# A change to a kernel

A Trainium2 kernel in raw Bass. Each change is traced through the code before it is run; then its result is given, and at the end why.

## The inputs

From the reference program:

~~~python
kernel_name = 'mk_adj_preln_d4_adj_r2_dc1f47'
~~~

The reference program's inputs, by name, type and shape:

~~~text
x: float32 [16, 512, 256]
adj: float32 [16, 512, 512]
L0_gnn_W1: float32 [512, 256]
L0_gnn_b1: float32 [512]
L0_gnn_gamma: float32 [512]
L0_gnn_beta: float32 [512]
L0_gnn_W2: float32 [256, 512]
L0_gnn_b2: float32 [256]
L1_gnn_Wv: float32 [256, 256]
L1_gnn_bv: float32 [256]
L1_gnn_aw: float32 [512, 1]
L1_gnn_ab: float32 [1]
L1_gnn_Wk: float32 [3, 256, 256]
L1_gnn_bk: float32 [3, 256]
L2_gnn_Wp: float32 [8, 256, 32]
L2_gnn_bp: float32 [8, 32]
L2_gnn_C: float32 [8, 32, 32]
L3_gnn_kernel: float32 [256, 256]
~~~

## The kernel

This version passes the check below. Parts that the changes do not touch are left out, as marked.

~~~python
from contextlib import ExitStack
import concourse.bass as bass
from concourse import mybir
F32 = mybir.dt.float32
F32R = mybir.dt.float32r
ALU = mybir.AluOpType
ACT = mybir.ActivationFunctionType
P = 128
EPS = 1e-5
SLOPE = 0.2
class Signal:
    def __init__(self, sem, per, step=1):
        self.sem, self.per, self.step = sem, per, step
    def after(self, b, k, ago=0):
        return b * (self.per * self.step) + (k - ago * self.per) * self.step
class Chain(Signal):
    def begin(self):
        self.n = 0
# ... lines 19 to 23 left out
def seen(b, ago):
    return not (isinstance(b, int) and b < ago)
def graph_layers(nc, x, adj, adjT, W1T, b1, gamma, beta, W2T, b2, WvT, bv, aw, ab, Wk, bk, Wp, bp, CT, K3, out):
    G, N, D = x.shape
# ... lines 28 to 30 left out
    HEADS = 2 * 4
    KH = D // HEADS
    UNITS = 2 * NT
    assert NT == 4 and DT == 2 and KH == 32 and DH == 512
    with ExitStack() as ctx:
        def sb(name, shape, dt=F32):
            return ctx.enter_context(nc.sbuf_tensor(name, shape, dt))
        def sem(name):
            return ctx.enter_context(nc.semaphore(name))
        x_in = sb("x_in", [P, NT, D])
        xf = sb("xf", [P, NT, D])
        adj_n = sb("adj_n", [P, NT, N])
        rows = sb("rows", [P, NT, N])
        wrow = sb("wrow", [P, N])
        inc_n = sb("inc_n", [P, NT, N], F32R)
        inc_t = sb("inc_t", [P, NT, N], F32R)
        hf = sb("hf", [P, NT, D])
        m1 = sb("m1", [P, 2, NT, D], F32R)
        m2 = sb("m2", [P, 2, NT * D], F32R)
        uz = sb("uz", [P, 2, 2 * N], F32R)
        at = sb("at", [P, NT, N])
        xb = sb("xb", [P, NT, D])
        hb = sb("hb", [P, NT, D])
        xp_n = sb("xp_n", [P, NT, D])
        xp_s = sb("xp_s", [P, 2, 2 * N], F32R)
        xc_s = sb("xc_s", [P, 2, 2 * N], F32R)
# ... lines 57 to 62 stand in the diff
        wk = sb("wk", [P, 2, DT, 2 * D], F32R)
        wq = sb("wq", [P, 2, DT, D + 2], F32R)
        v1 = sb("v1", [P, 2, DT, P], F32R)
# ... lines 66 to 85 left out
        bns_f = sb("bns_f", [P, NT, 6])
        mean_f = sb("mean_f", [P, 3, NT])
        tmp_f = sb("tmp_f", [P, 2, NT])
        var_f = sb("var_f", [P, 3, NT])
        rstd_f = sb("rstd_f", [P, 3, NT])
        bns_b = sb("bns_b", [P, NT, 6])
        mean_b = sb("mean_b", [P, 2, NT])
        tmp_b = sb("tmp_b", [P, 2, NT])
        var_b = sb("var_b", [P, 2, NT])
        rstd_b = sb("rstd_b", [P, 2, NT])
        msum = sb("msum", [P, NT])
        mask = sb("mask", [P, NT])
        ring_f = [ctx.enter_context(nc.psum_tensor(f"ring_f{i}", [P, N], F32)) for i in range(3)]
        ring_b = [ctx.enter_context(nc.psum_tensor(f"ring_b{i}", [P, 2, N], F32)) for i in range(2)]
        pv_acc = ctx.enter_context(nc.psum_tensor("pv_acc", [P, N], F32))
        T_M, T_U, T_CONV, T_ZT, T_XW, T_M2, T_Y, T_HT, T_SJ, T_Q, T_TT, T_R, T_X2 = (
            0, 2, 4, 8, 12, 14, 16, 18, 20, 21, 25, 29, 31)
        FRONT_TILES = 33
        H_M, H_U, H_ZT, H_XW, H_M2, H_HT, H_Q, H_TT, H_R = 0, 2, 4, 8, 10, 12, 14, 18, 22
        B_HT, B_XP, B_XC, B_XN, B_S, B_OT, B_TT, B_O = 0, 1, 2, 3, 4, 20, 21, 22
        BACK_TILES = 23
        def drained_at(tile):
            return tile + 1 if tile < T_SJ else tile
        def back_drained_at(tile):
            return {B_HT: 1, B_XC: 2, B_OT: 19, B_TT: 20}.get(tile, tile - B_S + 3)
        x_loaded = Signal(sem("x_loaded"), 1, 16)
        adj_loaded = Signal(sem("adj_loaded"), 1, 16)
        adjt_loaded = Signal(sem("adjt_loaded"), 1, 16)
        wrow_loaded = Signal(sem("wrow_loaded"), 1, 16)
        at_loaded = Signal(sem("at_loaded"), 1, 16)
        stk_p_loaded = Signal(sem("stk_p_loaded"), 16, 16)
        stk_c_loaded = Signal(sem("stk_c_loaded"), 16, 16)
        stored = Signal(sem("stored"), 1, 16)
        inc_made = Signal(sem("inc_made"), 2)
        var_made = Signal(sem("var_made"), 3)
        normed = Signal(sem("normed"), 2)
        h_hi_made = Signal(sem("h_hi_made"), 1)
        z_made = Signal(sem("z_made"), NT)
        si_made = Signal(sem("si_made"), NT)
        leaky_made = Signal(sem("leaky_made"), NT)
        trans_made = Signal(sem("trans_made"), NT)
# ... lines 127 to 132 stand in the diff
        dve_f = Chain(sem("dve_f"), 17)
        dve_b = Chain(sem("dve_b"), 6)
        h_made = Signal(sem("h_made"), 2)
# ... lines 136 to 141 left out
        hi_b_made = Signal(sem("hi_b_made"), 3)
        copied_b = Signal(sem("copied_b"), 3)
        tanh_made = Signal(sem("tanh_made"), 2 * UNITS)
        xh_copied = Signal(sem("xh_copied"), 2)
        rstd_made = Signal(sem("rstd_made"), 3)
        h_lo_made = Signal(sem("h_lo_made"), 1)
        xh_sum = Signal(sem("xh_sum"), 2)
        rstd_b_made = Signal(sem("rstd_b_made"), 2)
        xp_lo_made = Signal(sem("xp_lo_made"), 1)
        y_made = Signal(sem("y_made"), 1)
        full = Signal(sem("full"), FRONT_TILES)
        full_b = Signal(sem("full_b"), BACK_TILES)
        pv_made = Signal(sem("pv_made"), UNITS)
        par_loaded = sem("par_loaded")
        const_made = sem("const_made")
        set_dve = sem("set_dve")
        set_pe = sem("set_pe")
        PARAM_LOADS = 20
# ... lines 160 to 211 stand in the diff
            def load_x(b):
                sp.dma_start(x_in[:], nat(x[b])).then_inc(x_loaded.sem, 16)
            def load_adj(b):
                sp.dma_start(adj_n[:], nat(adj[b])).then_inc(adj_loaded.sem, 16)
            def load_wrow(b):
                sp.dma_start(wrow[:], adj[b][0:1, :].broadcast_to([P, N])).then_inc(wrow_loaded.sem, 16)
            def load_adjt(b):
                sp.dma_start(rows[:], nat(adjT[b])).then_inc(adjt_loaded.sem, 16)
            def load_at(b):
                sp.dma_start(at[:], nat(adjT[b])).then_inc(at_loaded.sem, 16)
# ... lines 222 to 230 left out
            with nc.allow_non_contiguous_dma(reason="parameter vectors as columns, once"):
# ... lines 232 to 244 left out
                    (ct[:], CT.rearrange("t p n -> p t n")),
                    (xh_t[0:64, 0, 0:256], bk[0:1, :].broadcast_to([64, D])),
                    (xh_t[0:64, 0, 256:512], bk[1:2, :].broadcast_to([64, D])),
# ... lines 248 to 308 stand in the diff
            pool.memset(ident[:], 0.0).then_inc(const_made, 1)
            pool.memset(mhalf[:], -0.5).then_inc(const_made, 1)
            pool.wait_ge(const_made, 2)
# ... lines 312 to 350 stand in the diff
                act.wait_ge(full.sem, full.after(b, tile + 1))
                src = ring_f[tile % 3]
                if scale is None:
                    act.activation(dst, src[:], ACT.Copy).then_inc(hi_made.sem, 1)
            def hi_scaled(b, k, tile, dst_tile, dst_of):
                act.wait_ge(full.sem, full.after(b, tile + 1))
                for i in range(2):
                    t = 2 * k + i
# ... lines 359 to 371 stand in the diff
            def f_conv1(b):
                for i in range(NT):
                    act.wait_ge(drained.sem, drained.after(b, drained_at(T_CONV + i)))
                    act.activation(rows[:, i], rows[:, i], ACT.Relu).then_inc(relu_made.sem, 1)
            def f_zT(b):
                for k in range(HT_):
                    hi(b, H_ZT + k, T_ZT + k, uz[:].rearrange("p a n -> p (a n)")[:, k * N:(k + 1) * N])
            def f_xw(b):
                for k in range(2):
                    hi(b, H_XW + k, T_XW + k, m1[:, 0, 2 * k:2 * k + 2].rearrange("p t d -> p (t d)"))
            def f_m2(b):
                for k in range(2):
                    hi_scaled(b, k, T_M2 + k, None, lambda t: m2[:, 0, t * D:(t + 1) * D])
            def f_hT(b):
                for c in range(2):
                    hi(b, H_HT + c, T_HT + c, uz[:, 0, c * N:(c + 1) * N])
            def f_q(b):
                act.wait_ge(full.sem, full.after(b, T_SJ + 1))
                act.activation(wrow[:], ring_f[T_SJ % 3][:], ACT.Copy).then_inc(sj_copied.sem, 1)
                for i in range(NT):
# ... lines 392 to 403 stand in the diff
            def f_tt(b):
                for j in range(NT):
                    hi(b, H_TT + j, T_TT + j, inc_n[:, j])
            def f_r(b):
                for k in range(2):
                    hi(b, H_R + k, T_R + k, m2[:, 0, k * 2 * D:(k + 1) * 2 * D])
            pair = lambda tile: ring_b[tile % 2]
            def k_norm2(b):
                act.wait_ge(normed_b.sem, normed_b.after(b, 1, ago=1))
                act.activation(hb[:], hb[:], ACT.Relu).then_inc(h_b_made.sem, 1)
            def k_hT(b):
                act.wait_ge(full_b.sem, full_b.after(b, B_HT + 1, ago=1))
                act.activation(stk_c[:, 0:2], pair(B_HT)[:], ACT.Copy).then_inc(hi_b_made.sem, 1)
            def k_xp(b):
                act.wait_ge(full_b.sem, full_b.after(b, B_XP + 1, ago=1))
# ... lines 419 to 422 left out
            def k_xc(b):
# ... lines 424 to 432 left out
            def k_unit(b, u):
                for half in range(2):
                    act.wait_ge(drained_b.sem, drained_b.after(b, back_drained_at(B_S + 2 * u + half), ago=1))
                    v = att[:, u % 2, 2 * half:2 * half + 2]
                    act.activation(v, v, ACT.Tanh).then_inc(tanh_made.sem, 1)
                if u == 4:
                    xh_copy(b, 0)
            def k_outT(b):
                xh_copy(b, 1)
            def k_norm3(b):
                act.wait_ge(normed_b.sem, normed_b.after(b, 2, ago=1))
                for i in range(NT):
                    ins = act.activation(hb[:, i], hb[:, i], ACT.Relu, accum_out=msum[:, i:i + 1])
                ins.then_inc(h_b_made.sem, 1)
            def k_ax(b):
                act.wait_ge(full_b.sem, full_b.after(b, B_TT + 1, ago=1))
                act.activation(stk_c[:, 0:2], pair(B_TT)[:], ACT.Copy).then_inc(hi_b_made.sem, 1)
            def k_out(b):
# ... lines 451 to 468 stand in the diff
            def step(ins, now=False):
                n_set[0] += 1
                ins.then_inc(set_dve, 1)
                if now:
                    dve.wait_ge(set_dve, n_set[0])
            stage, stage2 = att[:].rearrange("p a h n -> p (a h n)"), hb[:].rearrange("p t d -> p (t d)")
            ones, aw1_bc, bet_bc = xp_n[:, 0, 0:P], xp_n[:, 0, P:2 * P], xp_n[:, 1]
            step(dve.memset(ones, 1.0), now=True)
# ... lines 477 to 523 left out
            def stats(chain, b, ago, src, width, bns, mean, var, tmp, ready, given=None):
                if given is None:
                    for i in range(NT):
                        given = dve.bn_stats(bns[:, i], src[:, i])
                chain.link(given)
                here(chain, b, ago)
                dve.tensor_tensor(mean, bns[:, :, 1], bns[:, :, 4], ALU.add)
                dve.tensor_tensor(tmp[:, 0], bns[:, :, 1], bns[:, :, 4], ALU.subtract)
                chain.link(dve.tensor_tensor(tmp[:, 1], bns[:, :, 2], bns[:, :, 5], ALU.add))
                here(chain, b, ago)
                dve.tensor_scalar(mean, mean, 0.5, None, ALU.mult)
                dve.tensor_tensor(tmp[:, 0], tmp[:, 0], tmp[:, 0], ALU.mult)
                chain.link(dve.tensor_scalar(tmp[:, 1], tmp[:, 1], 1.0 / width, EPS, ALU.mult, ALU.add))
                here(chain, b, ago)
                dve.scalar_tensor_tensor(var, tmp[:, 0], 0.25, tmp[:, 1], ALU.mult, ALU.add)\
                   .then_inc(ready.sem, 1)
            def lo(b, k, tile, dst, hi_part):
                dve.wait_ge(hi_made.sem, hi_made.after(b, k + 1))
                dve.tensor_tensor(dst, ring_f[tile % 3][:], hi_part.bitcast(F32), ALU.subtract)\
                   .then_inc(drained.sem, 1)
            def lo_scaled(b, k, h, tile, dst_of, hi_of):
                dve.wait_ge(hi_made.sem, hi_made.after(b, h + 1))
                for i in range(2):
                    t = 2 * k + i
# ... lines 548 to 566 stand in the diff
                dve_f.link(dve.reciprocal(be[:], cnt[:]))
            def f_dn(b):
                dve.wait_ge(wrow_loaded.sem, wrow_loaded.after(b, 1))
                for i in range(NT):
                    ins = dve.scalar_tensor_tensor(rows[:, i], adj_n[:, i], 0.0, wrow[:], ALU.not_equal, ALU.mult,
                                                   accum_out=dsum[:, i:i + 1])
                dve_f.link(ins)
                here(dve_f, b)
                dve_f.link(dve.tensor_scalar(dmax[:], dsum[:], 1e-37, None, ALU.max))
                here(dve_f, b)
# ... lines 577 to 599 stand in the diff
                def node_stats(i):
                    dve.wait_ge(relu_made.sem, relu_made.after(b, i + 1))
                    return dve.bn_stats(bns_f[:, i], rows[:, i])
                for i in range(NT):
                    tile = T_CONV + i
                    dve.wait_ge(full.sem, full.after(b, tile + 1))
                    dve.scalar_tensor_tensor(rows[:, i], ring_f[tile % 3][:], dn[:, i:i + 1], b1_bc[:], ALU.mult,
                                             ALU.add).then_inc(drained.sem, 1)
# ... lines 608 to 610 left out
            def f_zT(b):
                dve.wait_ge(rstd_made.sem, rstd_made.after(b, 2))
                for i in range(NT):
                    dve.tensor_scalar(rows[:, i], rows[:, i], mean_f[:, 1, i:i + 1], rstd_f[:, 1, i:i + 1],
                                      ALU.subtract, ALU.mult).then_inc(z_made.sem, 1)
# ... lines 616 to 618 left out
            def f_xw(b):
# ... lines 620 to 622 left out
            def f_m2(b):
# ... lines 624 to 638 left out
            def f_norm1(b):
                dve.wait_ge(rstd_made.sem, rstd_made.after(b, 3))
                for i in range(NT):
                    ins = dve.tensor_scalar(hf[:, i], xf[:, i], mean_f[:, 2, i:i + 1], rstd_f[:, 2, i:i + 1],
                                            ALU.subtract, ALU.mult)
                ins.then_inc(normed.sem, 1)
            def f_hT(b):
                for c in range(2):
                    lo(b, H_HT + c, T_HT + c, uz[:, 1, c * N:(c + 1) * N], uz[:, 0, c * N:(c + 1) * N])
            def f_q(b):
                for i in range(NT):
                    tile = T_Q + i
                    dve.wait_ge(hi_made.sem, hi_made.after(b, H_Q + i + 1))
                    dve.tensor_scalar(si[:, i:i + 1], ring_f[tile % 3][:, D:D + 1], cst, None, ALU.add)\
# ... lines 653 to 663 stand in the diff
                                                   accum_out=rs[:, i:i + 1])
                dve_f.link(ins)
                here(dve_f, b)
# ... lines 667 to 672 stand in the diff
                       .then_inc(trans_made.sem, 1)
                dve_f.end()
            def f_tt(b):
                for j in range(NT):
                    lo(b, H_TT + j, T_TT + j, inc_t[:, j], inc_n[:, j])
            def f_r(b):
                for k in range(2):
# ... lines 680 to 708 stand in the diff
                   .then_inc(drained_b.sem, 1)
            def k_xp(b):
                if seen(b, 2):
                    dve.wait_ge(stk_p_loaded.sem, stk_p_loaded.after(b, 16, ago=2))
                dve.wait_ge(copied_b.sem, copied_b.after(b, 1, ago=1))
                dve.tensor_copy(xp_s[:, 0], att[:, 0, 0:2].rearrange("p t n -> p (t n)")).then_inc(xp_hi_made.sem, 1)
            def k_xc(b):
                dve.wait_ge(hi_b_made.sem, hi_b_made.after(b, 2, ago=1))
                dve.tensor_tensor(xc_s[:, 1], pair(B_XC)[:].rearrange("p t n -> p (t n)"), xc_s[:, 0].bitcast(F32),
                                  ALU.subtract).then_inc(drained_b.sem, 1)
            def k_unit(b, u):
                t = u % NT
                if u == 0:
# ... lines 722 to 727 stand in the diff
                    tile = B_S + 2 * u + half
                    dve.wait_ge(full_b.sem, full_b.after(b, tile + 1, ago=1))
                    dve.tensor_tensor(att[:, u % 2, 2 * half:2 * half + 2], pair(tile)[:],
# ... lines 731 to 736 stand in the diff
                    ins = dve.scalar_tensor_tensor(v, pair(B_OT)[:, g].rearrange("p (t d) -> p t d", t=NT), 0.0, v,
                                                   ALU.max, ALU.add)
                ins.then_inc(drained_b.sem, 1)
                dve.wait_ge(drained_b.sem, drained_b.after(b, back_drained_at(B_OT), ago=1))
# ... lines 741 to 761 stand in the diff
                for n, (lhsT, rhs) in enumerate(pairs):
                    ins = pe.matmul(dst, lhsT, rhs, start=(n == 0), stop=(n == len(pairs) - 1),
                                    skip_group_check=True)
                return ins
            def three(lh, ll, rh, rl):
                return [(lh, rh), (lh, rl), (ll, rh)]
            stage, stage2 = att[:].rearrange("p a h n -> p (a h n)"), hb[:].rearrange("p t d -> p (t d)")
# ... lines 769 to 780 left out
            products(ring_b[0][:, 0, 0:2], [(ones, bva)]).then_inc(set_pe, 1)
            pe.wait_ge(set_dve, SET_DONE)
            def bank(b, tile):
# ... lines 784 to 790 left out
                return ring_f[tile % 3]
            def bank_b(b, tile):
                before, ago = (tile - 2, 1) if tile >= 2 else ({0: B_O, 1: B_TT}[tile], 2)
                if before in (B_XP, B_XN, B_O):
                    if seen(b, ago):
                        pe.wait_ge(copied_b.sem, copied_b.after(b, {B_XP: 1, B_XN: 2, B_O: 3}[before], ago=ago))
                else:
                    if seen(b, ago):
# ... lines 799 to 819 stand in the diff
                for i in range(NT):
                    ps = bank(b, T_CONV + i)
# ... lines 822 to 825 left out
                    products(ps[:], pairs).then_inc(full.sem, 1)
            def f_zT(b):
                pe.wait_ge(z_made.sem, z_made.after(b, NT))
                for k in range(HT_):
                    ps = bank(b, T_ZT + k)
                    for i in range(NT):
                        ins = pe.transpose(ps[:, i * P:(i + 1) * P], rows[:, i, k * P:(k + 1) * P], ident[:])
                    ins.then_inc(full.sem, 1)
            def f_xw(b):
                pe.wait_ge(drained.sem, drained.after(b, drained_at(T_ZT + 3)))
                zh, zl = (a[:].rearrange("p a n -> p (a n)") for a in (uz, m2))
                for q in range(2):
                    ps = bank(b, T_XW + q)
# ... lines 839 to 955 left out
            def k_unit(b, u):
                g, t = divmod(u, NT)
                if u == 0:
                    pe.wait_ge(stk_p_loaded.sem, stk_p_loaded.after(b, 16, ago=1))
                    pe.wait_ge(stk_c_loaded.sem, stk_c_loaded.after(b, 16, ago=1))
                for half in range(2):
                    ps = bank_b(b, B_S + 2 * u + half)
                    for k in range(2):
                        h = 4 * g + 2 * half + k
                        ins = products(ps[:, k], [(stk_p[:, h, t * P:(t + 1) * P], stk_c[:, h])])
                    ins.then_inc(full_b.sem, 1)
                if u:
                    attend(b, u - 1)
            def k_outT(b):
                attend(b, UNITS - 1)
                ps = bank_b(b, B_OT)
# ... lines 972 to 975 left out
                ins.then_inc(full_b.sem, 1)
            def k_ax(b):
                pe.wait_ge(h_b_made.sem, h_b_made.after(b, 2, ago=1))
                ps = bank_b(b, B_TT)
                for c in range(DT):
                    ins = products(ps[:, c], [(hb[:, t, c * P:(c + 1) * P], at[:, t]) for t in range(NT)])
                ins.then_inc(full_b.sem, 1)
            def k_out(b):
                pe.wait_ge(drained_b.sem, drained_b.after(b, back_drained_at(B_TT), ago=1))
                ps = bank_b(b, B_O)
                for i in range(NT):
                    pairs = []
                    for c in range(DT):
                        v = slice(i * P, (i + 1) * P)
# ... lines 990 to 1002 stand in the diff
    from concourse.bass_utils import run_bass_kernel_spmd
    a = {k: np.asarray(v) for k, v in inputs.items()}
# ... lines 1005 to 1030 left out
~~~

## The check

Each version is built for the chip and then run in the instruction-level simulator with its race detector on. The run must end, and the outputs must be finite and agree with the reference within bounds. A version can fail by a data race, a semaphore race, a deadlock, NaN or inf, wrong values, a read of memory that it has not written, or a refusal by the build. The simulator fills memory that was never written with NaN and refuses most reads of bytes that still belong to an earlier tile.

## Change 1, to the kernel above

~~~diff
--- before.py
+++ after.py
@@ -57,6 +57,7 @@
         stk_p = sb("stk_p", [P, HEADS, N], F32R)
         stk_c = sb("stk_c", [P, HEADS, N], F32R)
         att = sb("att", [P, 2, 4, N])
+        y_part = att[:, 1, 0:2].rearrange("p t (u d) -> p (t u) d", d=D)
         xh_t = sb("xh_t", [P, 2, N])
         w1 = sb("w1", [P, 2, DT, DH], F32R)
         w2 = sb("w2", [P, 2, HT_, D], F32R)
@@ -127,6 +128,7 @@
         drained = Signal(sem("drained"), FRONT_TILES - 1)
         var_b_made = Signal(sem("var_b_made"), 2)
         normed_b = Signal(sem("normed_b"), 2)
+        x_kept = Signal(sem("x_kept"), 1)
         xp_hi_made = Signal(sem("xp_hi_made"), 1)
         mask_made = Signal(sem("mask_made"), 1)
         drained_b = Signal(sem("drained_b"), 20)
@@ -160,52 +162,14 @@
         SET_DONE = 50
         BE_LINK = 5
         block = ctx.enter_context(nc.Block())
-        def run_steps(front, back):
-            f = front if front else (lambda step: None)
-            k = back if back else (lambda step: None)
-            f("prep")
-            k("stats2")
-            f("norm0")
-            k("norm2")
-            k("hT")
-            f("m")
-            k("xp")
-            f("u")
-            k("xc")
-            f("conv1")
-            k("unit0")
-            f("zT")
-            k("unit1")
-            f("xw")
-            k("unit2")
-            f("m2")
-            k("unit3")
-            f("y")
-            k("unit4")
-            f("norm1")
-            k("unit5")
-            f("hT")
-            f("q")
-            k("unit6")
-            f("alpha")
-            k("unit7")
-            f("tt")
-            k("outT")
-            f("r")
-            k("norm3")
-            k("ax")
-            k("out")
-            f("x2")
-        def program(engine, front_steps, back_steps):
-            def front(b):
-                return lambda step: front_steps[step](b) if step in front_steps else None
-            def back(b):
-                return lambda step: back_steps[step](b) if step in back_steps else None
-            run_steps(front(0), None)
-            run_steps(front(1), back(1))
-            with engine.Fori(2, G) as b:
-                run_steps(front(b), back(b))
-            run_steps(None, back(G))
+        def all_turns(engine, turn):
+            turn(-1, front=False, back=False)
+            turn(0, back=False)
+            turn(1)
+            with engine.Fori(2, G - 1) as b:
+                turn(b)
+            turn(G - 1, ahead=False)
+            turn(G, front=False, ahead=False)
         @block.sync
         def _(sp):
             nat = lambda a: a.rearrange("(t p) n -> p t n", p=P)
@@ -248,61 +212,46 @@
                 ):
                     sp.dma_start(dst, src).then_inc(par_loaded, 16)
                 sp.dma_start(xh_t[0:64, 1, 0:256], bk[2:3, :].broadcast_to([64, D])).then_inc(par_loaded, 16)
-            def prefetch(b):
-                def x_next():
+            def stack(b, dst, src, part, group, loaded):
+                for h in range(4):
+                    sp.dma_start(
+                        dst[32 * group:32 * group + 32, h:HEADS:4, :].bitcast(F32),
+                        src[32 * h:32 * h + 32, part, :].rearrange("p (t n) -> p t n", t=2).bitcast(F32),
+                    ).then_inc(loaded.sem, 16)
+            def stacks(b):
+                if seen(b, 2):
+                    sp.wait_ge(full_b.sem, full_b.after(b, B_S + 2 * UNITS, ago=2))
+                sp.wait_ge(xp_hi_made.sem, xp_hi_made.after(b, 1, ago=1))
+                stack(b, stk_p, xp_s, 0, 0, stk_p_loaded)
+                stack(b, stk_p, xp_s, 0, 2, stk_p_loaded)
+                sp.wait_ge(xp_lo_made.sem, xp_lo_made.after(b, 1, ago=1))
+                stack(b, stk_p, xp_s, 1, 1, stk_p_loaded)
+                stack(b, stk_p, xp_s, 1, 3, stk_p_loaded)
+                sp.wait_ge(hi_b_made.sem, hi_b_made.after(b, 2, ago=1))
+                stack(b, stk_c, xc_s, 0, 0, stk_c_loaded)
+                stack(b, stk_c, xc_s, 0, 1, stk_c_loaded)
+                sp.wait_ge(drained_b.sem, drained_b.after(b, back_drained_at(B_XC), ago=1))
+                stack(b, stk_c, xc_s, 1, 2, stk_c_loaded)
+                stack(b, stk_c, xc_s, 1, 3, stk_c_loaded)
+            def turn(b, front=True, back=True, ahead=True):
+                if back:
+                    stacks(b)
+                if front and ahead:
                     sp.wait_ge(xh_sum.sem, xh_sum.after(b, 1))
                     load_x(b + 1)
-                def wrow_adj_next():
                     sp.wait_ge(leaky_made.sem, leaky_made.after(b, NT))
                     load_wrow(b + 1)
                     sp.wait_ge(trans_made.sem, trans_made.after(b, NT))
                     load_adj(b + 1)
-                def adjt_next():
                     sp.wait_ge(full.sem, full.after(b, T_TT + NT))
                     load_adjt(b + 1)
-                return {"conv1": x_next, "tt": wrow_adj_next, "r": adjt_next}
-            def stacks(b):
-                def place(dst, src, part, group, sig):
-                    for h in range(4):
-                        sp.dma_start(
-                            dst[32 * group:32 * group + 32, h:HEADS:4, :].bitcast(F32),
-                            src[32 * h:32 * h + 32, part, :].rearrange("p (t n) -> p t n", t=2).bitcast(F32),
-                        ).then_inc(sig.sem, 16)
-                if seen(b, 2):
-                    sp.wait_ge(full_b.sem, full_b.after(b, B_S + 2 * UNITS, ago=2))
-                sp.wait_ge(xp_hi_made.sem, xp_hi_made.after(b, 1, ago=1))
-                place(stk_p, xp_s, 0, 0, stk_p_loaded)
-                place(stk_p, xp_s, 0, 2, stk_p_loaded)
-                sp.wait_ge(xp_lo_made.sem, xp_lo_made.after(b, 1, ago=1))
-                place(stk_p, xp_s, 1, 1, stk_p_loaded)
-                place(stk_p, xp_s, 1, 3, stk_p_loaded)
-                sp.wait_ge(hi_b_made.sem, hi_b_made.after(b, 2, ago=1))
-                place(stk_c, xc_s, 0, 0, stk_c_loaded)
-                place(stk_c, xc_s, 0, 1, stk_c_loaded)
-                sp.wait_ge(drained_b.sem, drained_b.after(b, back_drained_at(B_XC), ago=1))
-                place(stk_c, xc_s, 1, 2, stk_c_loaded)
-                place(stk_c, xc_s, 1, 3, stk_c_loaded)
-            def store(b):
-                sp.wait_ge(full_b.sem, full_b.after(b, B_TT + 1, ago=1))
-                if not (isinstance(b, int) and b == G):
-                    load_at(b)
-                sp.wait_ge(y_made.sem, y_made.after(b, 1, ago=1))
-                sp.dma_start(nat(out[b - 1]), hb[:]).then_inc(stored.sem, 16)
-            def turn(b, has_front=True, has_back=True, has_next=True):
-                nxt = prefetch(b) if has_next else {}
-                if has_back:
-                    stacks(b)
-                for step in ("conv1", "tt", "r"):
-                    if step in nxt:
-                        nxt[step]()
-                if has_back:
-                    store(b)
-            turn(0, has_back=False)
-            turn(1)
-            with sp.Fori(2, G - 1) as b:
-                turn(b)
-            turn(G - 1, has_next=False)
-            turn(G, has_next=False)
+                if back:
+                    if front:
+                        sp.wait_ge(full_b.sem, full_b.after(b, B_TT + 1, ago=1))
+                        load_at(b)
+                    sp.wait_ge(y_made.sem, y_made.after(b, 1, ago=1))
+                    sp.dma_start(nat(out[b - 1]), xb[:]).then_inc(stored.sem, 16)
+            all_turns(sp, turn)
             sp.wait_ge(stored.sem, 16 * G)
         @block.gpsimd
         def _(pool):
@@ -312,39 +261,48 @@
             pool.affine_select(out=ident[:], in_=ident[:], compare_op=ALU.not_equal, fill=1.0, base=0,
                                pattern=[[-1, P]], channel_multiplier=1).then_inc(const_made, 1)
             pool.wait_ge(par_loaded, 16 * PARAM_LOADS)
-            def rstd(b, k):
-                pool.wait_ge(var_made.sem, var_made.after(b, k + 1))
+            def rstd(b, k, ago=0):
+                pool.wait_ge(var_made.sem, var_made.after(b, k + 1, ago))
                 pool.tensor_tensor(rstd_f[:, k], var_f[:, k], mhalf[:], ALU.pow).then_inc(rstd_made.sem, 1)
             def rstd_back(b, k):
                 pool.wait_ge(var_b_made.sem, var_b_made.after(b, k + 1, ago=1))
                 pool.tensor_tensor(rstd_b[:, k], var_b[:, k], mhalf[:], ALU.pow).then_inc(rstd_b_made.sem, 1)
-            def f_norm0(b):
-                rstd(b, 0)
-            def f_m(b):
-                pool.wait_ge(h_hi_made.sem, h_hi_made.after(b, 1))
-                pool.tensor_tensor(m2[:, 1], hf[:].rearrange("p t d -> p (t d)"), m2[:, 0].bitcast(F32),
-                                   ALU.subtract).then_inc(h_lo_made.sem, 1)
+            def a_norm0(b):
+                rstd(b, 0, ago=-1)
+            def a_h0(b):
+                pool.wait_ge(h_hi_made.sem, h_hi_made.after(b, 1, ago=-1))
+                pool.tensor_tensor(m1[:, 1], hf[:], m1[:, 0].bitcast(F32), ALU.subtract)\
+                    .then_inc(h_lo_made.sem, 1)
+            def f_sum(b):
+                if seen(b, 1):
+                    pool.wait_ge(x_kept.sem, x_kept.after(b, 1, ago=1))
                 pool.tensor_tensor(xf[:], x_in[:], hf[:], ALU.add).then_inc(xh_sum.sem, 1)
                 pool.wait_ge(xh_sum.sem, xh_sum.after(b, 1))
                 pool.tensor_tensor(xf[:], xf[:], b2_bc[:].unsqueeze(1).broadcast_to([P, NT, D]),
                                    ALU.add).then_inc(xh_sum.sem, 1)
+            def f_rstd1(b):
+                rstd(b, 1)
+            def f_rstd2(b):
+                rstd(b, 2)
+            def k_rstd2(b):
+                rstd_back(b, 0)
+            def k_rstd3(b):
+                rstd_back(b, 1)
             def k_xp(b):
                 pool.wait_ge(xp_hi_made.sem, xp_hi_made.after(b, 1, ago=1))
                 pool.tensor_tensor(xp_s[:, 1], att[:, 0, 0:2].rearrange("p t n -> p (t n)"),
                                    xp_s[:, 0].bitcast(F32), ALU.subtract).then_inc(xp_lo_made.sem, 1)
-            def k_out(b):
+            def k_y(b):
                 pool.wait_ge(copied_b.sem, copied_b.after(b, 3, ago=1))
-                pool.tensor_tensor(hb[:], hb[:], xb[:], ALU.add).then_inc(y_made.sem, 1)
-            program(pool, {
-                "norm0": f_norm0, "m": f_m,
-                "zT": lambda b: rstd(b, 1),
-                "norm1": lambda b: rstd(b, 2),
-            }, {
-                "norm2": lambda b: rstd_back(b, 0),
-                "xp": k_xp,
-                "norm3": lambda b: rstd_back(b, 1),
-                "out": k_out,
-            })
+                pool.tensor_tensor(xb[:], y_part, xb[:], ALU.add).then_inc(y_made.sem, 1)
+            def turn(b, front=True, back=True, ahead=True):
+                for present, step in (
+                    (back, k_rstd2), (front, f_sum), (back, k_xp), (front, f_rstd1), (front, f_rstd2),
+                    (ahead, a_norm0), (back, k_rstd3), (ahead, a_h0), (back, k_y),
+                ):
+                    if present:
+                        step(b)
+            all_turns(pool, turn)
         @block.scalar
         def _(act):
             def hi(b, k, tile, dst, scale=None, half=None):
@@ -359,13 +317,13 @@
                     ins = act.activation(dst_of(t), ring_f[tile % 3][:, i * D:(i + 1) * D], ACT.Copy,
                                          scale=be[:, t:t + 1])
                 ins.then_inc(hi_made.sem, 1)
-            def relu_h(b, k):
-                act.wait_ge(normed.sem, normed.after(b, k + 1))
+            def relu_h(b, k, ago=0):
+                act.wait_ge(normed.sem, normed.after(b, k + 1, ago))
                 act.activation(hf[:], hf[:], ACT.Relu).then_inc(h_made.sem, 1)
             def f_m(b):
                 act.wait_ge(dve_f.sem, dve_f.after(b, BE_LINK))
                 for k in range(2):
-                    hi_scaled(b, k, T_M + k, None, lambda t: m1[:, 0, t])
+                    hi_scaled(b, k, T_M + k, None, lambda t: m2[:, 0, t * D:(t + 1) * D])
             def f_u(b):
                 for c in range(2):
                     hi(b, H_U + c, T_U + c, uz[:, 0, c * N:(c + 1) * N])
@@ -392,12 +350,13 @@
                     tile = T_Q + i
                     act.wait_ge(full.sem, full.after(b, tile + 1))
                     act.activation(m1[:, 0, i], ring_f[tile % 3][:, 0:D], ACT.Copy).then_inc(hi_made.sem, 1)
-            def f_alpha(b):
+            def f_scores(b):
                 act.wait_ge(sj_copied.sem, sj_copied.after(b, 1))
                 for i in range(NT):
                     act.wait_ge(si_made.sem, si_made.after(b, i + 1))
                     act.activation(rows[:, i], wrow[:], ACT.Identity, bias=si[:, i:i + 1], scale=1.0)\
                        .then_inc(e_made.sem, 1)
+            def f_exp(b):
                 for i in range(NT):
                     act.wait_ge(leaky_made.sem, leaky_made.after(b, i + 1))
                     act.activation(rows[:, i], rows[:, i], ACT.Exp).then_inc(exp_made.sem, 1)
@@ -451,18 +410,27 @@
                 act.wait_ge(full_b.sem, full_b.after(b, B_O + 1, ago=1))
                 act.wait_ge(mask_made.sem, mask_made.after(b, 1, ago=1))
                 for i in range(NT):
-                    ins = act.activation(hb[:, i], pair(B_O)[:, i // 2, (i % 2) * D:(i % 2) * D + D], ACT.Relu,
+                    ins = act.activation(y_part[:, i], pair(B_O)[:, i // 2, (i % 2) * D:(i % 2) * D + D], ACT.Relu,
                                          scale=mask[:, i:i + 1])
                 ins.then_inc(copied_b.sem, 1)
             act.wait_ge(set_dve, SET_DONE)
-            program(act, {
-                "norm0": lambda b: relu_h(b, 0), "m": f_m, "u": f_u, "conv1": f_conv1, "zT": f_zT, "xw": f_xw,
-                "m2": f_m2, "norm1": lambda b: relu_h(b, 1), "hT": f_hT, "q": f_q, "alpha": f_alpha, "tt": f_tt,
-                "r": f_r,
-            }, {
-                "norm2": k_norm2, "hT": k_hT, "xp": k_xp, "xc": k_xc, "outT": k_outT, "norm3": k_norm3, "ax": k_ax,
-                "out": k_out, **{f"unit{u}": (lambda b, u=u: k_unit(b, u)) for u in range(UNITS)},
-            })
+            def a_h0(b):
+                relu_h(b, 0, ago=-1)
+            def f_norm1(b):
+                relu_h(b, 1)
+            def unit(u):
+                return lambda b: k_unit(b, u)
+            def turn(b, front=True, back=True, ahead=True):
+                for present, step in (
+                    (front, f_m), (back, k_norm2), (back, k_hT), (front, f_u), (back, k_xp), (front, f_conv1),
+                    (back, k_xc), (front, f_zT), (back, unit(0)), (front, f_xw), (back, unit(1)), (front, f_m2),
+                    (back, unit(2)), (back, unit(3)), (front, f_norm1), (back, unit(4)), (front, f_hT), (front, f_q),
+                    (front, f_scores), (back, unit(5)), (front, f_exp), (back, unit(6)), (back, unit(7)),
+                    (front, f_tt), (back, k_outT), (ahead, a_h0), (back, k_norm3), (front, f_r), (back, k_ax), (back, k_out),
+                ):
+                    if present:
+                        step(b)
+            all_turns(act, turn)
         @block.vector
         def _(dve):
             n_set = [0]
@@ -548,19 +516,17 @@
                     ins = dve.scalar_tensor_tensor(dst_of(t), ring_f[tile % 3][:, i * D:(i + 1) * D], be[:, t:t + 1],
                                                    hi_of(t).bitcast(F32), ALU.mult, ALU.subtract)
                 ins.then_inc(drained.sem, 1)
-            def f_prep(b):
-                dve_f.begin()
-                dve.wait_ge(x_loaded.sem, x_loaded.after(b, 1))
-                stats(dve_f, b, 0, x_in, D, bns_f, mean_f[:, 0], var_f[:, 0], tmp_f, var_made)
-                dve.wait_ge(adjt_loaded.sem, adjt_loaded.after(b, 1))
+            def f_H(b):
+                dve.wait_ge(adj_loaded.sem, adj_loaded.after(b, 1))
                 if seen(b, 1):
                     dve.wait_ge(full.sem, full.after(b, FRONT_TILES, ago=1))
+                dve.tensor_scalar(inc_n[:], adj_n[:], 0.0, None, ALU.not_equal).then_inc(inc_made.sem, 1)
+            def f_HT(b):
+                dve.wait_ge(adjt_loaded.sem, adjt_loaded.after(b, 1))
                 for j in range(NT):
                     ins = dve.tensor_scalar(inc_t[:, j], rows[:, j], 0.0, None, ALU.not_equal, ALU.add,
                                             accum_out=cnt[:, j:j + 1])
                 ins.then_inc(inc_made.sem, 1)
-                dve.wait_ge(adj_loaded.sem, adj_loaded.after(b, 1))
-                dve.tensor_scalar(inc_n[:], adj_n[:], 0.0, None, ALU.not_equal).then_inc(inc_made.sem, 1)
                 dve.wait_ge(inc_made.sem, inc_made.after(b, 2))
                 dve_f.link(dve.tensor_scalar(cnt[:], cnt[:], 1.0, None, ALU.max))
                 here(dve_f, b)
@@ -577,23 +543,26 @@
                 dve_f.link(dve.reciprocal(dmax[:], dmax[:]))
                 here(dve_f, b)
                 dve.scalar_tensor_tensor(dn[:], dsum[:], 0.0, dmax[:], ALU.is_gt, ALU.mult)
-            def norm(b, k):
-                dve.wait_ge(rstd_made.sem, rstd_made.after(b, k + 1))
-            def f_norm0(b):
-                dve.wait_ge(rstd_made.sem, rstd_made.after(b, 1))
+            def a_stats0(b):
+                dve_f.begin()
+                dve.wait_ge(x_loaded.sem, x_loaded.after(b, 1, ago=-1))
+                stats(dve_f, b, -1, x_in, D, bns_f, mean_f[:, 0], var_f[:, 0], tmp_f, var_made)
+            def a_norm0(b):
+                dve.wait_ge(rstd_made.sem, rstd_made.after(b, 1, ago=-1))
                 for i in range(NT):
                     ins = dve.tensor_scalar(hf[:, i], x_in[:, i], mean_f[:, 0, i:i + 1], rstd_f[:, 0, i:i + 1],
                                             ALU.subtract, ALU.mult)
                 ins.then_inc(normed.sem, 1)
-                f_dn(b)
+            def a_h0(b):
+                dve.wait_ge(h_made.sem, h_made.after(b, 1, ago=-1))
+                if seen(b, 0):
+                    dve.wait_ge(full.sem, full.after(b, T_R + 2))
+                dve.tensor_copy(m1[:, 0], hf[:]).then_inc(h_hi_made.sem, 1)
             def f_m(b):
-                dve.wait_ge(h_made.sem, h_made.after(b, 1))
-                dve.tensor_copy(m2[:, 0], hf[:].rearrange("p t d -> p (t d)")).then_inc(h_hi_made.sem, 1)
-            def f_m_lo(b):
-                for k in range(2):
-                    lo_scaled(b, k, H_M + k, T_M + k, lambda t: m1[:, 1, t], lambda t: m1[:, 0, t])
+                for k in range(2):
+                    lo_scaled(b, k, H_M + k, T_M + k, lambda t: m2[:, 1, t * D:(t + 1) * D],
+                              lambda t: m2[:, 0, t * D:(t + 1) * D])
             def f_u(b):
-                f_m_lo(b)
                 for c in range(2):
                     lo(b, H_U + c, T_U + c, uz[:, 1, c * N:(c + 1) * N], uz[:, 0, c * N:(c + 1) * N])
             def f_conv1(b):
@@ -653,11 +622,12 @@
                        .then_inc(si_made.sem, 1)
                     dve.tensor_tensor(m1[:, 1, i], ring_f[tile % 3][:, 0:D], m1[:, 0, i].bitcast(F32), ALU.subtract)\
                        .then_inc(drained.sem, 1)
-            def f_alpha(b):
+            def f_leaky(b):
                 for i in range(NT):
                     dve.wait_ge(e_made.sem, e_made.after(b, i + 1))
                     dve.scalar_tensor_tensor(rows[:, i], rows[:, i], SLOPE, rows[:, i], ALU.mult, ALU.max)\
                        .then_inc(leaky_made.sem, 1)
+            def f_alpha(b):
                 for i in range(NT):
                     dve.wait_ge(exp_made.sem, exp_made.after(b, i + 1))
                     ins = dve.scalar_tensor_tensor(rows[:, i], adj_n[:, i], 1.0, rows[:, i], ALU.mult, ALU.mult,
@@ -667,6 +637,7 @@
                 dve_f.link(dve.tensor_scalar(rs[:], rs[:], 1e-12, None, ALU.add))
                 here(dve_f, b)
                 dve_f.link(dve.reciprocal(rs[:], rs[:]))
+            def f_trans(b):
                 here(dve_f, b)
                 for i in range(NT):
                     dve.tensor_scalar(rows[:, i], rows[:, i], rs[:, i:i + 1], None, ALU.mult)\
@@ -680,29 +651,29 @@
                     v = slice(k * 2 * D, (k + 1) * 2 * D)
                     lo(b, H_R + k, T_R + k, m2[:, 1, v], m2[:, 0, v])
             def f_x2(b):
-                if seen(b, 1):
-                    dve.wait_ge(y_made.sem, y_made.after(b, 1, ago=1))
                 for k in range(2):
                     tile = T_X2 + k
                     dve.wait_ge(full.sem, full.after(b, tile + 1))
                     v = slice(2 * k, 2 * k + 2)
-                    dve.scalar_tensor_tensor(xb[:, v], ring_f[tile % 3][:].rearrange("p (t d) -> p t d", t=2), 0.0,
+                    dve.scalar_tensor_tensor(xf[:, v], ring_f[tile % 3][:].rearrange("p (t d) -> p t d", t=2), 0.0,
                                              xf[:, v], ALU.max, ALU.add).then_inc(drained.sem, 1)
             pair = lambda tile: ring_b[tile % 2]
             def k_stats2(b):
                 dve_b.begin()
                 dve.wait_ge(drained.sem, drained.after(b, drained_at(T_X2 + 1), ago=1))
-                stats(dve_b, b, 1, xb, D, bns_b, mean_b[:, 0], var_b[:, 0], tmp_b, var_b_made)
-            def norm_back(b, k):
+                stats(dve_b, b, 1, xf, D, bns_b, mean_b[:, 0], var_b[:, 0], tmp_b, var_b_made)
+            def norm_back(b, k, src):
                 dve.wait_ge(rstd_b_made.sem, rstd_b_made.after(b, k + 1, ago=1))
                 for i in range(NT):
-                    ins = dve.tensor_scalar(hb[:, i], xb[:, i], mean_b[:, k, i:i + 1], rstd_b[:, k, i:i + 1],
+                    ins = dve.tensor_scalar(hb[:, i], src[:, i], mean_b[:, k, i:i + 1], rstd_b[:, k, i:i + 1],
                                             ALU.subtract, ALU.mult)
                 ins.then_inc(normed_b.sem, 1)
             def k_norm2(b):
+                norm_back(b, 0, xf)
+            def k_keep(b):
                 if seen(b, 2):
                     dve.wait_ge(stored.sem, stored.after(b, 1, ago=2))
-                norm_back(b, 0)
+                dve.tensor_copy(xb[:], xf[:]).then_inc(x_kept.sem, 1)
             def k_hT(b):
                 dve.wait_ge(hi_b_made.sem, hi_b_made.after(b, 1, ago=1))
                 dve.tensor_tensor(stk_c[:, 2:4], pair(B_HT)[:], stk_c[:, 0:2].bitcast(F32), ALU.subtract)\
@@ -722,6 +693,8 @@
                     dve.wait_ge(at_loaded.sem, at_loaded.after(b, 1, ago=1))
                     dve.wait_ge(xp_lo_made.sem, xp_lo_made.after(b, 1, ago=1))
                     dve.wait_ge(full_b.sem, full_b.after(b, B_XN + 1, ago=1))
+                if u == 1 and seen(b, 2):
+                    dve.wait_ge(y_made.sem, y_made.after(b, 1, ago=2))
                 if u >= 2:
                     dve.wait_ge(pv_made.sem, pv_made.after(b, u - 1, ago=1))
                 for half in range(2):
@@ -731,6 +704,7 @@
                                       at[:, t].unsqueeze(1).broadcast_to([P, 2, N]), ALU.mult)\
                        .then_inc(drained_b.sem, 1)
             def k_outT(b):
+                dve.wait_ge(x_kept.sem, x_kept.after(b, 1, ago=1))
                 dve.wait_ge(full_b.sem, full_b.after(b, B_OT + 1, ago=1))
                 for g in range(2):
                     v = xb[:, :, g * P:(g + 1) * P]
@@ -741,21 +715,29 @@
                 stats(dve_b, b, 1, xb, D, bns_b, mean_b[:, 1], var_b[:, 1], tmp_b, var_b_made)
                 dve_b.end()
             def k_norm3(b):
-                norm_back(b, 1)
-            def k_ax(b):
+                norm_back(b, 1, xb)
+            def k_mask(b):
                 dve.wait_ge(h_b_made.sem, h_b_made.after(b, 2, ago=1))
                 dve.tensor_scalar(mask[:], msum[:], 0.0, None, ALU.is_gt).then_inc(mask_made.sem, 1)
+            def k_ax(b):
                 dve.wait_ge(hi_b_made.sem, hi_b_made.after(b, 3, ago=1))
                 dve.tensor_tensor(stk_c[:, 2:4], pair(B_TT)[:], stk_c[:, 0:2].bitcast(F32), ALU.subtract)\
                    .then_inc(drained_b.sem, 1)
-            program(dve, {
-                "prep": f_prep, "norm0": f_norm0, "m": f_m, "u": f_u, "conv1": f_conv1, "zT": f_zT, "xw": f_xw,
-                "m2": f_m2, "y": f_y, "norm1": f_norm1, "hT": f_hT, "q": f_q, "alpha": f_alpha, "tt": f_tt, "r": f_r,
-                "x2": f_x2,
-            }, {
-                "stats2": k_stats2, "norm2": k_norm2, "hT": k_hT, "xp": k_xp, "xc": k_xc, "outT": k_outT,
-                "norm3": k_norm3, "ax": k_ax, **{f"unit{u}": (lambda b, u=u: k_unit(b, u)) for u in range(UNITS)},
-            })
+            def unit(u):
+                return lambda b: k_unit(b, u)
+            def turn(b, front=True, back=True, ahead=True):
+                for present, step in (
+                    (front, f_H), (front, f_HT), (back, k_stats2), (front, f_m), (back, k_norm2), (back, k_keep),
+                    (front, f_dn), (back, k_hT), (front, f_u), (back, k_xp), (front, f_conv1), (back, k_xc),
+                    (front, f_zT), (back, unit(0)), (front, f_xw), (back, unit(1)), (front, f_m2), (back, unit(2)),
+                    (front, f_y), (back, unit(3)), (front, f_norm1), (back, unit(4)), (front, f_hT), (front, f_q),
+                    (front, f_leaky), (back, unit(5)), (front, f_alpha), (back, unit(6)), (front, f_trans),
+                    (back, unit(7)), (front, f_tt), (ahead, a_stats0), (back, k_outT), (ahead, a_norm0),
+                    (back, k_norm3), (back, k_mask), (front, f_r), (ahead, a_h0), (back, k_ax), (front, f_x2),
+                ):
+                    if present:
+                        step(b)
+            all_turns(dve, turn)
         @block.tensor
         def _(pe):
             def products(dst, pairs):
@@ -799,21 +781,22 @@
                         pe.wait_ge(drained_b.sem, drained_b.after(b, back_drained_at(before), ago=ago))
                 return ring_b[tile % 2]
             def f_m(b):
-                pe.wait_ge(inc_made.sem, inc_made.after(b, 2))
+                pe.wait_ge(inc_made.sem, inc_made.after(b, 1))
                 pe.wait_ge(h_hi_made.sem, h_hi_made.after(b, 1))
                 pe.wait_ge(h_lo_made.sem, h_lo_made.after(b, 1))
                 for k in range(2):
                     ps = bank(b, T_M + k)
                     for e in (2 * k, 2 * k + 1):
                         ins = products(ps[:, (e % 2) * D:(e % 2 + 1) * D],
-                                       [(inc_n[:, i, e * P:(e + 1) * P], m2[:, part, i * D:(i + 1) * D])
+                                       [(inc_n[:, i, e * P:(e + 1) * P], m1[:, part, i])
                                         for i in range(NT) for part in (0, 1)])
                     ins.then_inc(full.sem, 1)
             def f_u(b):
+                pe.wait_ge(inc_made.sem, inc_made.after(b, 2))
                 pe.wait_ge(drained.sem, drained.after(b, drained_at(T_M + 1)))
                 for c in range(2):
                     ps = bank(b, T_U + c)
-                    products(ps[:], [(m1[:, part, j, c * P:(c + 1) * P], inc_t[:, j])
+                    products(ps[:], [(m2[:, part, j * D + c * P:j * D + (c + 1) * P], inc_t[:, j])
                                      for j in range(NT) for part in (0, 1)]).then_inc(full.sem, 1)
             def f_conv1(b):
                 pe.wait_ge(drained.sem, drained.after(b, drained_at(T_U + 1)))
@@ -990,13 +973,19 @@
                         pairs += three(stk_c[:, c, v], stk_c[:, 2 + c, v], k3[:, 0, c], k3[:, 1, c])
                     ins = products(ps[:, i // 2, (i % 2) * D:(i % 2 + 1) * D], pairs)
                 ins.then_inc(full_b.sem, 1)
-            program(pe, {
-                "m": f_m, "u": f_u, "conv1": f_conv1, "zT": f_zT, "xw": f_xw, "m2": f_m2, "y": f_y, "hT": f_hT,
-                "q": f_q, "tt": f_tt, "r": f_r, "x2": f_x2,
-            }, {
-                "hT": k_hT, "xp": k_xp, "xc": k_xc, "outT": k_outT, "ax": k_ax, "out": k_out,
-                **{f"unit{u}": (lambda b, u=u: k_unit(b, u)) for u in range(UNITS)},
-            })
+            def unit(u):
+                return lambda b: k_unit(b, u)
+            def turn(b, front=True, back=True, ahead=True):
+                for present, step in (
+                    (front, f_m), (back, k_hT), (front, f_u), (back, k_xp), (front, f_conv1), (back, k_xc),
+                    (front, f_zT), (back, unit(0)), (front, f_xw), (back, unit(1)), (front, f_m2), (back, unit(2)),
+                    (front, f_y), (back, unit(3)), (back, unit(4)), (front, f_hT), (front, f_q), (back, unit(5)),
+                    (back, unit(6)), (back, unit(7)), (front, f_tt), (back, k_outT), (front, f_r), (back, k_ax),
+                    (front, f_x2), (back, k_out),
+                ):
+                    if present:
+                        step(b)
+            all_turns(pe, turn)
 def kernel(**inputs):
     import numpy as np
     import concourse.bacc as bacc
~~~

### Trace

1. The diff in order.
   - `y_part` is a view of `att[:, 1, 0:2]`, and `x_kept` is a new semaphore.
   - `all_turns` replaces `program`: turns -1, 0, 1, loop 2..G-2, G-1, G, with an `ahead` part for batch b+1.
   - SP is restructured and the store source becomes `xb`.
   - Pool gets `a_norm0`, `a_h0` on `m1`, `f_sum` with an `x_kept` wait, and `k_y` into `xb`.
   - ACT moves the edge features to `m2`, splits scores from exp and writes `y_part`.
   - DVE splits prep into `f_H`, `f_HT`, `a_stats0`; `f_x2` writes `xf`; `k_keep` copies `xf` to `xb`; `k_unit` gains a `y_made` wait.
   - PE swaps `m1` and `m2` in `f_m` and `f_u`, and its waits on `inc_made` change.

2. Shapes. N = 512 and D = 256 (DT == 2), so "p t (u d) -> p (t u) d" gives [P, 4, 256] over 1024 contiguous floats. `y_part[:, i]` is [P, 256], the shape of the PSUM slice and of `xb[:, i]`. Pool reads and writes only SBUF. No SBUF tensor is added.

3. Turn -1. SP does nothing, because `front` and `back` are false. DVE waits `x_loaded.after(-1, 1, ago=-1)` = -16 + 32 = 16. Pool waits `var_made` at -3 + 4 = 1; DVE waits `rstd_made` at 1; ACT waits `normed` at -2 + 3 = 1; DVE waits `h_made` at 1; `seen(-1, 0)` is false, so the `full` wait is skipped. Pool waits `h_hi_made` at 1. PE in turn 0 waits `h_hi_made` and `h_lo_made` at 1. The initial loads stand in left-out lines. Middle turn b: `normed` goes 2b+2 (`f_norm1`), then 2b+3 (`a_norm0`), and ACT waits in that order. Pool makes `rstd_made` 3b+2, 3b+3, 3b+4 as DVE awaits them. At G-1 nothing is ahead.

4. Does `dve_f` still count 17 and `BE_LINK` 5? `a_stats0` begins and links 3; the next turn's `f_HT` links 4 (the max) and 5 (the reciprocal). `f_trans` ends the chain before the same turn's `a_stats0` begins it again. The build-time count entering the loop is 3 and leaving it is 3, so turn G-1 continues correctly. No link was added or dropped.

5. Is `m1` free when h0 of b+1 arrives? The f_q parts live there until `f_r`. DVE `a_h0` waits `full.after(b, T_R + 2)` = 33b+31, both R tiles. Pool writes `m1[:, 1]` only after `h_hi_made`, so it is behind that too. ACT next writes `m1` in `f_xw`, far behind the M tiles that read h0.

6. Is `m2` free for the edge features? ACT writes it after `full` of T_M, which PE issues behind `f_x2(b-1)`; matmuls complete in program order, as the Trainium skill's TensorE page states. `f_u` reads `m2[:, part, j * D + c * P : ...]` after `drained` of T_M+1, the low part. zT's low part overwrites `m2` only after T_ZT, behind the U tiles.

7. `inc_made`: the first increment is now `inc_n`, and `f_m` waits for 1. The second is the last column block of `inc_t`, and `f_u` waits for 2. The wait for `FRONT_TILES` of b-1 (33b) moved into `f_H`, ahead of both writes. The `cnt` read waits for 2.

8. `xf` now lives into the next turn. DVE reads it in `k_stats2`, `k_norm2` and `k_keep`; Pool's `f_sum(b)` overwrites it. The wait is `x_kept.after(b, 1, ago=1)` = b. Turn 1's `k_keep` makes 1, turn b's makes b. The VectorE queue is strict FIFO, so the earlier reads stand before that increment. `k_stats2` waits `drained` for T_X2+1. Turn 0 has no earlier reader.

9. `hf`. Pool's `f_sum(b)` reads it; `f_norm1` overwrites it after `rstd_made` 3, which Pool issues after `f_sum` and which depends on the y stage built upon its sum. That y stage is partly left out. `a_norm0` overwrites `hf` after `f_hT` on DVE, which waited for ACT, which waited for PE's `full` of T_HT. `x_in` is reloaded after `xh_sum` 2b+1, and DVE's read of it lies behind the h0 chain.

10. `xb`. `f_x2` lost its `y_made` wait, but it no longer touches `xb`. `k_keep` waits `stored.after(b, 1, ago=2)` = 16(b-1). Turn 2 waits for 16, the one store of turn 1; turn G waits for 16(G-1). The next store needs `y_made` of this turn, which follows `k_keep`, so other increments cannot meet that wait. `k_outT` waits `x_kept` = b, closing the DVE write then read. `k_y` comes after `copied_b` 3, behind PE's use of norm3's result.

11. `hb` lost the `stored` wait. It is no longer stored or read by Pool. Its last reader is PE `k_ax(b-1)`, and DVE `k_ax` waited `hi_b_made` 3, which follows that tile.

12. `y_part` shares bytes with odd units. ACT writes it after `full_b` of B_O, behind `attend(7)`. Unit 1 of the next turn overwrites it: its wait is `y_made.after(b, 1, ago=2)` = b-1, the count after turn b-1. Turn 1 has no earlier y. Unit 0 and `k_xp` use slot 0. The left-out lines of ACT's `k_xc` cannot be checked for slot 1.

13. Does the new order deadlock? Up to unit 2 all engines keep one order.
    - DVE unit 4 waits `pv_made` 3, from PE unit 3. PE unit 4's `attend(3)` needs tanh of unit 3, before ACT's `f_norm1`. PE `f_hT` needs `h_made`, which needs DVE `f_norm1`, before unit 4.
    - `f_leaky`, unit 5, `f_alpha` on DVE face `f_scores`, unit 5, `f_exp` on ACT; PE unit 5 follows `f_q`.
    - DVE unit 6 needs `pv_made` 5 from PE unit 5; unit 7 needs 6 from PE unit 6. PE `f_tt` follows unit 7, as on DVE and ACT.

14. Turn end. DVE `a_stats0` needs `load_x(b+1)`, issued after `stacks(b)` and `xh_sum`, both early. Pool runs `a_norm0`, `k_rstd3`, `a_h0`, `k_y`; DVE offers `a_stats0`, `k_outT`, `a_norm0`, `k_norm3`, then `a_h0`: no cycle. `k_mask` needs ACT `k_norm3`, before ACT `f_r`. PE does `f_r`, `k_ax`, `f_x2`, `k_out`; `f_x2` needs DVE `f_r`, and `k_out` needs DVE `k_ax`. Across the turn, `f_H` needs `load_adj`, which SP issues after `trans_made`.

15. Same-engine reads: `dn` is used after T_CONV, which needs the U-tile `drained` increments issued after `f_dn`. `rs` is guarded by `here(dve_f, b)` at the start of `f_trans`.

16. Weighing. No fault was found on the printed lines. The riskiest new access is Pool's overwrite of `xf` beside DVE's late reads, closed by `pool.wait_ge(x_kept.sem, x_kept.after(b, 1, ago=1))`. Next is `y_part`, closed by the `y_made` wait at unit 1. The residue lies in left-out lines. The forecast is a pass.

Verdict before the run: it passes the check (chance of passing: 84 in 100).

### Result

The version passed the check.

## Why change 1 passed

A near version deadlocked:

~~~text
DeadlockException: Deadlock detected!
simulate(): machine quiescent with 50 timeline(s) still parked — deadlock:
  core 0 I-124: parked on SemWait { wait: SyncWait { sync_type: semaphore, id: 114, ant_name: Some("leaky_made"), wait_mode: sem_ge_imm, wait_value: Some(8), wait_reg: None }, receive_overhead_ns: 0 }
  core 0 I-1615: parked on SemWait { wait: SyncWait { sync_type: semaphore, id: 129, ant_name: Some("e_made"), wait_mode: sem_ge_imm, wait_value: Some(5), wait_reg: None }, receive_overhead_ns: 7 }
[cut]
~~~

From that version to this one:

~~~diff
--- before.py
+++ after.py
@@ -351,5 +351,5 @@
                     act.wait_ge(full.sem, full.after(b, tile + 1))
                     act.activation(m1[:, 0, i], ring_f[tile % 3][:, 0:D], ACT.Copy).then_inc(hi_made.sem, 1)
-            def f_alpha(b):
+            def f_scores(b):
                 act.wait_ge(sj_copied.sem, sj_copied.after(b, 1))
                 for i in range(NT):
@@ -357,4 +357,5 @@
                     act.activation(rows[:, i], wrow[:], ACT.Identity, bias=si[:, i:i + 1], scale=1.0)\
                        .then_inc(e_made.sem, 1)
+            def f_exp(b):
                 for i in range(NT):
                     act.wait_ge(leaky_made.sem, leaky_made.after(b, i + 1))
@@ -425,6 +426,6 @@
                     (back, k_xc), (front, f_zT), (back, unit(0)), (front, f_xw), (back, unit(1)), (front, f_m2),
                     (back, unit(2)), (back, unit(3)), (front, f_norm1), (back, unit(4)), (front, f_hT), (front, f_q),
-                    (back, unit(5)), (front, f_alpha), (back, unit(6)), (back, unit(7)), (front, f_tt),
-                    (back, k_outT), (ahead, a_h0), (back, k_norm3), (front, f_r), (back, k_ax), (back, k_out),
+                    (front, f_scores), (back, unit(5)), (front, f_exp), (back, unit(6)), (back, unit(7)),
+                    (front, f_tt), (back, k_outT), (ahead, a_h0), (back, k_norm3), (front, f_r), (back, k_ax), (back, k_out),
                 ):
                     if present:
~~~

The easiest place to break was the cross-engine order around unit 5. DVE runs `(front, f_leaky), (back, unit(5)), (front, f_alpha)`. `f_leaky` needs `e_made`, which ACT makes from the scores. ACT's unit 5 needs `drained_b`, which DVE increments only in its own unit 5, after `f_leaky`. The line that keeps this right is ACT's `(front, f_scores), (back, unit(5)), (front, f_exp)`: the scores come before the unit. The exponentials come after it, which the waits allow but do not require, since `f_leaky` on DVE also stands before its unit 5.

The near version ran `(back, unit(5)), (front, f_alpha)` on ACT, with scores and exponentials in one step. In turn 1 DVE parks on `e_made` 1·4+1 = 5, the printed value. ACT would be parked on `drained_b` at 13 for unit 5's first half; that entry is not among the printed ones. The parked `leaky_made` 8 is likely SP's wait before `load_wrow`, 1·4+4, a follower of the cycle. Turn 0 has no back part, so the cycle first closes in turn 1.

The rule comes from the code's waits and each engine's in-order stream; the message confirms the `e_made` side. The moved buffers also hold: `x_kept` guards `xf`, `stored` guards `xb`, and `y_made` guards `y_part`. A chip run of either version is not run.

The trace in hindsight. The forecast was right. Step 13 decided it: it set "f_leaky, unit 5, f_alpha on DVE" against "f_scores, unit 5, f_exp on ACT", exactly the order that the near version lacks. It stated the pairing but did not write out the `e_made` and `drained_b` waits that force the scores ahead of unit 5. Recounted values agree: `full` 33b+31, `stored` 16(b-1), `x_kept` b, `y_made` b-1 and `pv_made` 3, 5 and 6. Step 9 leaned on a partly left-out y stage, step 12 on left-out lines of ACT's `k_xc`, and step 3 on left-out initial loads. The pass settles these doubts for the simulator's check only.

To carry over. When interleaved steps are reordered per engine, check each step that both makes and awaits a cross-engine signal: where the unit here waits for another engine's unit, the half that this other engine awaits before its unit must be issued before the unit here too. Splitting the step there does this; by the printed waits, moving the whole step ahead of the unit would also avoid this cycle, but that was not run.
